# A change to a kernel

A Trainium2 kernel in Tile. Each change is traced through the code before it is run; then its result is given, and at the end why.

## The inputs

The reference program's inputs, by name, type and shape:

~~~text
x: float32 [8, 112, 512]
ctx_512: float32 [8, 375, 128]
L0_attn_Wq: float32 [512, 512]
L0_attn_bq: float32 [512]
L0_attn_Wk: float32 [512, 512]
L0_attn_bk: float32 [512]
L0_attn_Wv: float32 [512, 512]
L0_attn_bv: float32 [512]
L0_attn_Wo: float32 [512, 512]
L0_attn_bo: float32 [512]
L0_xattn_Wq: float32 [512, 512]
L0_xattn_Wkv_expand: float32 [1024, 128]
L0_xattn_Wout: float32 [512, 512]
L0_ffn_w_gating: float32 [2, 512, 2048]
L0_ffn_w_linear: float32 [2048, 512]
~~~

## The kernel

This version passes the check below.

~~~python
from contextlib import ExitStack
import concourse.bass as bass
import concourse.tile as tile
from concourse import bass_utils, mybir
from concourse.masks import make_identity
from concourse._compat import with_exitstack
F32 = mybir.dt.float32
FR = mybir.dt.float32r
BF = mybir.dt.bfloat16
F8 = mybir.dt.float8e4
I32 = mybir.dt.int32
AF = mybir.ActivationFunctionType
ALU = mybir.AluOpType
PSUM = bass.MemoryType.PSUM
B = 8
S = 112
D = 512
H = 16
DH = 32
NC_ = 4
GB = 4
NG = B // GB
GT = GB * S
HID = 2048
NH = HID // 128
SCALE = 1.0 / 32.0 ** 0.5
NEG = -1.0e30
BIG = 3.0e38
EPS = 1e-5
@with_exitstack
def kernel_body(
    ctx: ExitStack,
    tc: tile.TileContext,
    x, ctxT, Wq, bq, bqs, Wk, bk, bks, Wv, bv, Wo, bo,
    xWqT, WkvT, WoutT, wgat, wlin, cosT, sinT, cmask, out,
):
    nc = tc.nc
    const = ctx.enter_context(tc.tile_pool(name="const", bufs=1))
    wpool = ctx.enter_context(tc.tile_pool(name="w", bufs=1))
    wst = ctx.enter_context(tc.tile_pool(name="wst", bufs=2))
    act = ctx.enter_context(tc.tile_pool(name="act", bufs=1))
    sb = ctx.enter_context(tc.tile_pool(name="sb", bufs=2))
    small = ctx.enter_context(tc.tile_pool(name="small", bufs=4))
    p_s = ctx.enter_context(tc.tile_pool(name="p_s", bufs=1, space=PSUM))
    p_m = ctx.enter_context(tc.tile_pool(name="p_m", bufs=4, space=PSUM))
    ident = const.tile([128, 128], F32, name="ident")
    make_identity(nc, ident)
    x_sb = act.tile([S, B, D], F32, name="x_sb")
    for b in range(B):
        nc.sync.dma_start(out=x_sb[:, b, :], in_=x[b])
    def load_split(name, src, shape, bufs_tag, bufs):
        hi = wpool.tile(shape, FR, tag=bufs_tag + "h", name=name + "h", bufs=bufs)
        lo = wpool.tile(shape, FR, tag=bufs_tag + "l", name=name + "l", bufs=bufs)
        nc.gpsimd.dma_start(out=hi, in_=src)
        for c in range(4):
            st = wst.tile([128, 512], F32, tag="wst", name=name + f"s{c}")
            if len(shape) == 3:
                hs, ls, ss = hi[:, c, :], lo[:, c, :], src[:, c, :]
            else:
                w = shape[1] // 4
                sl = slice(c * w, (c + 1) * w)
                hs, ls, ss = hi[:, sl], lo[:, sl], src[:, sl]
                st = st[:, :w]
            nc.sync.dma_start(out=st, in_=ss)
            nc.vector.tensor_tensor(ls, st, hs.bitcast(F32), ALU.subtract)
        return hi, lo
    def wload(name, w):
        return load_split(name, w.rearrange("(c p) n -> p c n", p=128), [128, 4, 512], "w", 4)
    def col4(name, v):
        t = const.tile([128, 4], F32, name=name)
        nc.sync.dma_start(out=t, in_=v.rearrange("(c p) -> p c", p=128), allow_slow_non_contiguous=True)
        return t
    wq = wload("wq", Wq)
    wk = wload("wk", Wk)
    cos = const.tile([128, S], F32, name="cos")
    nc.sync.dma_start(out=cos, in_=cosT)
    sin = const.tile([128, S], F32, name="sin")
    nc.sync.dma_start(out=sin, in_=sinT)
    mask = const.tile([S, S], F32, name="mask")
    nc.sync.dma_start(out=mask, in_=cmask)
    bq_t = col4("bq_t", bq)
    bqs_t = col4("bqs_t", bqs)
    bk_t = col4("bk_t", bk)
    bks_t = col4("bks_t", bks)
    bv_t = const.tile([S, D], F32, name="bv_t")
    nc.sync.dma_start(out=bv_t, in_=bv.rearrange("(o n) -> o n", o=1).broadcast_to([S, D]))
    bo_t = const.tile([S, D], F32, name="bo_t")
    nc.sync.dma_start(out=bo_t, in_=bo.rearrange("(o n) -> o n", o=1).broadcast_to([S, D]))
    wv = wload("wv", Wv)
    wo = wload("wo", Wo)
    def layernorm(b, name):
        xb = x_sb[:, b, :]
        st = small.tile([S, 6], F32, tag="st", name=f"st{name}")
        nc.vector.bn_stats(st, xb)
        mv = small.tile([S, 2], F32, tag="mv", name=f"mv{name}")
        nc.vector.bn_aggr(mv, st)
        v = small.tile([S, 1], F32, tag="v", name=f"v{name}")
        nc.vector.tensor_scalar(v, mv[:, 1:2], EPS, None, ALU.add)
        sh = small.tile([S, 1], I32, tag="sh", name=f"sh{name}")
        nc.vector.tensor_scalar(sh, v.bitcast(I32), 1, None, ALU.logical_shift_right)
        yi = small.tile([S, 1], I32, tag="yi", name=f"yi{name}")
        nc.vector.tensor_scalar(yi, sh, -1.0, float(0x5F3759DF), ALU.mult, ALU.add)
        y = yi.bitcast(F32)
        for i in range(3):
            t = small.tile([S, 1], F32, tag="nt", name=f"nt{name}{i}")
            nc.vector.scalar_tensor_tensor(t, y, v, y, ALU.mult, ALU.mult)
            u = small.tile([S, 1], F32, tag="nu", name=f"nu{name}{i}")
            nc.vector.tensor_scalar(u, t, -0.5, 1.5, ALU.mult, ALU.add)
            y2 = small.tile([S, 1], F32, tag="ny", name=f"ny{name}{i}")
            nc.vector.tensor_tensor(y2, y, u, ALU.mult)
            y = y2
        xn = sb.tile([S, D], F32, tag="xn", name=f"xn{name}")
        nc.vector.tensor_scalar(xn, xb, mv[:, 0:1], y, ALU.subtract, ALU.mult)
        ps = p_m.tile([128, 4, S], F32, tag="m", name=f"lt{name}")
        for c in range(4):
            nc.tensor.transpose(ps[:, c, :], xn[:, c * 128 : (c + 1) * 128], ident[:S, :S])
        return ps
    def split_evac(hi, lo, src):
        nc.scalar.copy(hi, src)
        nc.vector.tensor_tensor(lo, src, hi.bitcast(F32), ALU.subtract)
    def mm3(ps, pairs):
        n = len(pairs) * 3
        i = 0
        for (lh, ll), (rh, rl) in pairs:
            for a, r in ((lh, rh), (lh, rl), (ll, rh)):
                nc.tensor.matmul(out=ps, lhsT=a, rhs=r, start=(i == 0), stop=(i == n - 1))
                i += 1
    def xnT_tiles(g, name):
        hi = act.tile([128, 4, GT], FR, tag="xnh", name=f"xh{name}{g}")
        lo = act.tile([128, 4, GT], FR, tag="xnl", name=f"xl{name}{g}")
        return hi, lo
    def proj_fm(w, xn, m, name):
        ps = p_m.tile([128, GT], F32, tag="m", name=name)
        mm3(ps, [((w[0][:, c, m * 128 : (m + 1) * 128], w[1][:, c, m * 128 : (m + 1) * 128]),
                  (xn[0][:, c, :], xn[1][:, c, :])) for c in range(4)])
        return ps
    cosb = cos.unsqueeze(1).broadcast_to([128, GB, S])
    sinb = sin.unsqueeze(1).broadcast_to([128, GB, S])
    swap = [i ^ 1 for i in range(32)]
    def rope_evac(dst, ps, b1, b2, name):
        psv = ps.rearrange("p (b s) -> p b s", b=GB)
        dv = dst.rearrange("p (b s) -> p b s", b=GB)
        sh = sb.tile([128, GB, S], F32, tag="rsh", name=f"rsh{name}")
        nc.vector.stream_shuffle(sh.rearrange("p b s -> p (b s)"), ps, swap)
        nc.vector.scalar_tensor_tensor(dv, psv, b1, cosb, ALU.add, ALU.mult)
        t2 = sb.tile([128, GB, S], F32, tag="rt2", name=f"rt2{name}")
        nc.vector.scalar_tensor_tensor(t2, sh, b2, sinb, ALU.add, ALU.mult)
        nc.vector.tensor_tensor(dv, dv, t2, ALU.add)
    s_ps = p_s.tile([S, 4, 512], F32, name="s_ps")
    def attention(q, k, v, boff, bi, name):
        ts = slice(boff * S, (boff + 1) * S)
        nm = small.tile([S, H], F32, tag="nm", name=f"nm{name}")
        l = small.tile([S, H], F32, tag="l", name=f"l{name}")
        av = p_m.tile([128, 4, S], F32, tag="m", name=f"av{name}")
        for c in range(4):
            sm = sb.tile([S, 4, S], F32, tag="sm", name=f"sm{name}{c}", bufs=2)
            for r in range(4):
                rs = slice(r * 32, (r + 1) * 32)
                nc.tensor.matmul(out=s_ps[:, r, c * S : (c + 1) * S], lhsT=q[rs, c, ts], rhs=k[rs, c, ts],
                                 start=True, stop=True)
            for r in range(4):
                h = c * 4 + r
                nc.vector.tensor_tensor_reduce(
                    sm[:, r, :], s_ps[:, r, c * S : (c + 1) * S], mask, -SCALE, BIG,
                    ALU.add, ALU.min, nm[:, h : h + 1])
                nc.scalar.activation(sm[:, r, :], sm[:, r, :], AF.Exp, bias=nm[:, h : h + 1],
                                     scale=-1.0, accum_out=l[:, h : h + 1])
            pt = p_m.tile([S, 4, S], F32, tag="m", name=f"pt{name}{c}")
            for r in range(4):
                nc.tensor.transpose(pt[:, r, :], sm[:, r, :], ident[:S, :S])
            pts = sb.tile([S, 4, S], F32, tag="pts", name=f"pts{name}{c}", bufs=2)
            if c % 2 == 0:
                nc.scalar.copy(pts, pt)
            else:
                nc.vector.tensor_copy(pts, pt)
            for r in range(4):
                h = c * 4 + r
                nc.tensor.matmul(out=av[r * 32 : (r + 1) * 32, c, :], lhsT=v[:, h * 32 : (h + 1) * 32],
                                 rhs=pts[:, r, :], start=True, stop=True)
        rl = small.tile([S, H], F32, tag="rl", name=f"rl{name}")
        nc.vector.reciprocal(rl, l)
        rb = p_m.tile([128, 4, S], F32, tag="m", name=f"rb{name}")
        rlx = sb.tile([S, H, DH], F32, tag="rlx", name=f"rlx{name}", bufs=1)
        nc.gpsimd.tensor_copy(rlx, rl.unsqueeze(2).broadcast_to([S, H, DH]))
        for c in range(4):
            nc.tensor.transpose(rb[:, c, :], rlx[:, c * 4 : c * 4 + 4, :].rearrange("p h d -> p (h d)"), ident[:S, :S])
        rbs = sb.tile([128, 4, S], F32, tag="rbs", name=f"rbs{name}")
        nc.scalar.copy(rbs, rb)
        ot = rbs
        nc.vector.tensor_tensor(ot, av, rbs, ALU.mult)
        oh = sb.tile([128, 4, S], FR, tag="oh", name=f"oh{name}")
        ol = sb.tile([128, 4, S], FR, tag="ol", name=f"ol{name}")
        split_evac(oh, ol, ot)
        return oh, ol
    def out_proj(w, o, b, name):
        ps = p_m.tile([S, D], F32, tag="m", name=name)
        mm3(ps, [((o[0][:, c, :], o[1][:, c, :]), (w[0][:, c, :], w[1][:, c, :])) for c in range(4)])
        nc.vector.tensor_tensor(x_sb[:, b, :], ps, x_sb[:, b, :], ALU.add)
    def ln_group(g, name):
        xn = xnT_tiles(g, name)
        for j in range(GB):
            ps = layernorm(g * GB + j, f"{name}{g}_{j}")
            sl = slice(j * S, (j + 1) * S)
            split_evac(xn[0][:, :, sl], xn[1][:, :, sl], ps)
        return xn
    def qk_tiles(g, name):
        q = act.tile([128, 4, GT], F32, tag="q", name=f"q{name}{g}", bufs=1)
        k = act.tile([128, 4, GT], F32, tag="k", name=f"k{name}{g}", bufs=1)
        return q, k
    qkv = []
    for g in range(NG):
        xn = ln_group(g, "a")
        q, k = qk_tiles(g, "a")
        for m in range(4):
            rope_evac(q[:, m, :], proj_fm(wq, xn, m, f"pq{g}{m}"), bq_t[:, m : m + 1], bqs_t[:, m : m + 1], f"q{g}{m}")
            rope_evac(k[:, m, :], proj_fm(wk, xn, m, f"pk{g}{m}"), bk_t[:, m : m + 1], bks_t[:, m : m + 1], f"k{g}{m}")
        vs = []
        for j in range(GB):
            ps = p_m.tile([S, D], F32, tag="m", name=f"pv{g}{j}")
            sl = slice(j * S, (j + 1) * S)
            mm3(ps, [((xn[0][:, c, sl], xn[1][:, c, sl]), (wv[0][:, c, :], wv[1][:, c, :])) for c in range(4)])
            v = act.tile([S, D], F32, tag="v", name=f"v{g}{j}", bufs=4)
            nc.vector.tensor_tensor(v, ps, bv_t, ALU.add)
            vs.append(v)
            b = g * GB + j
            nc.gpsimd.tensor_tensor(x_sb[:, b, :], x_sb[:, b, :], bo_t, ALU.add)
        for j in range(GB):
            b = g * GB + j
            o = attention(q, k, vs[j], j, b, f"a{b}")
            out_proj(wo, o, b, f"po{b}")
    wxq = wload("wxq", xWqT)
    wkv = load_split("wkv", WkvT, [128, 1024], "wkv", 1)
    wxo = wload("wxo", WoutT)
    ch = act.tile([128, GT], FR, tag="ch", name="ch", bufs=1)
    cl = act.tile([128, GT], FR, tag="cl", name="cl", bufs=1)
    for g in range(NG):
        cf = sb.tile([128, GT], F32, tag="cf", name=f"cf{g}", bufs=1)
        for t, eng in ((ch, nc.gpsimd), (cf, nc.sync)):
            eng.dma_start(out=t.rearrange("p (b s) -> p b s", b=GB),
                          in_=ctxT[:, g * GB : (g + 1) * GB, 0:S])
        nc.vector.tensor_tensor(cl, cf, ch.bitcast(F32), ALU.subtract)
        q, k = qk_tiles(g, "x")
        for m in range(4):
            ps = p_m.tile([128, GT], F32, tag="m", name=f"xk{g}{m}")
            sl = slice(m * 128, (m + 1) * 128)
            mm3(ps, [((wkv[0][:, sl], wkv[1][:, sl]), (ch, cl))])
            nc.scalar.copy(k[:, m, :], ps)
        vs = []
        for j in range(GB):
            ps = p_m.tile([S, D], F32, tag="m", name=f"xv{g}{j}")
            sl = slice(j * S, (j + 1) * S)
            mm3(ps, [((ch[:, sl], cl[:, sl]), (wkv[0][:, 512:], wkv[1][:, 512:]))])
            v = act.tile([S, D], F32, tag="v", name=f"xvs{g}{j}", bufs=4)
            nc.scalar.copy(v, ps)
            vs.append(v)
        xn = ln_group(g, "x")
        for m in range(4):
            nc.scalar.copy(q[:, m, :], proj_fm(wxq, xn, m, f"xq{g}{m}"))
        for j in range(GB):
            b = g * GB + j
            o = attention(q, k, vs[j], j, b, f"x{b}")
            out_proj(wxo, o, b, f"xo{b}")
    wg = wpool.tile([128, 2, 4, HID], F8, tag="fwg", name="wg")
    for i in range(2):
        nc.gpsimd.dma_start(out=wg[:, i, :, :], in_=wgat[i].rearrange("(c p) n -> p c n", p=128))
    wl = wpool.tile([128, NH, D], F8, tag="fwl", name="wl")
    nc.gpsimd.dma_start(out=wl, in_=wlin.rearrange("(c p) n -> p c n", p=128))
    for g in range(NG):
        x8 = act.tile([128, 4, GT], F8, tag="x8", name=f"x8{g}")
        for j in range(GB):
            ps = layernorm(g * GB + j, f"f{g}_{j}")
            nc.vector.tensor_copy(x8[:, :, j * S : (j + 1) * S], ps, saturate=True)
        a8 = act.tile([128, NH, GT], F8, tag="q", name=f"a8{g}", bufs=1)
        for m in range(NH):
            ms = slice(m * 128, (m + 1) * 128)
            pss = []
            for i in range(2):
                ps = p_m.tile([128, GT], F32, tag="m", name=f"ff{g}{m}{i}")
                for c in range(4):
                    nc.tensor.matmul(out=ps, lhsT=wg[:, i, c, ms], rhs=x8[:, c, :], start=(c == 0), stop=(c == 3))
                pss.append(ps)
            gb = sb.tile([128, GT], BF, tag="gb", name=f"gb{g}{m}")
            nc.scalar.copy(gb, pss[0])
            gl = sb.tile([128, GT], BF, tag="gl", name=f"gl{g}{m}")
            nc.scalar.activation(gl, gb, AF.Gelu_apprx_tanh)
            fb = sb.tile([128, GT], BF, tag="fb", name=f"fb{g}{m}")
            nc.vector.tensor_copy(fb, pss[1])
            ab = sb.tile([128, GT], BF, tag="ab", name=f"ab{g}{m}")
            nc.vector.tensor_tensor(ab, gl, fb, ALU.mult)
            nc.vector.tensor_copy(a8[:, m, :], ab, saturate=True)
        for j in range(GB):
            b = g * GB + j
            ps = p_m.tile([S, D], F32, tag="m", name=f"fo{b}")
            for m in range(NH):
                nc.tensor.matmul(out=ps, lhsT=a8[:, m, j * S : (j + 1) * S], rhs=wl[:, m, :],
                                 start=(m == 0), stop=(m == NH - 1))
            ob = sb.tile([S, D], BF, tag="ob", name=f"ob{b}")
            nc.scalar.copy(ob, ps)
            nc.vector.tensor_tensor(x_sb[:, b, :], x_sb[:, b, :], ob, ALU.add)
            nc.sync.dma_start(out=out[b], in_=x_sb[:, b, :])
_NAMES = ["x", "ctxT", "Wq", "bq", "bqs", "Wk", "bk", "bks", "Wv", "bv", "Wo", "bo",
          "xWqT", "WkvT", "WoutT", "wgat", "wlin", "cosT", "sinT", "cmask"]
def kernel(**inputs):
    import numpy as np
    import concourse.bacc as _bacc
    import concourse.tile as _tile
    from concourse.bass_utils import run_bass_kernel_spmd as _run
    pos = np.arange(S, dtype=np.float32)[None, :]
    exps = -np.arange(0, DH, 2, dtype=np.float32) / np.float32(DH)
    thetas = np.repeat(np.power(np.float32(10000.0), exps).astype(np.float32), 2)
    ang = (thetas[:, None] * pos).astype(np.float32)
    cosT = np.tile(np.cos(ang), (4, 1)).astype(np.float32)
    sgn = np.where(np.arange(DH) % 2 == 0, -1.0, 1.0).astype(np.float32)[:, None]
    sinT = np.tile(np.sin(ang) * sgn, (4, 1)).astype(np.float32)
    cmask = np.where(np.arange(S)[None, :] > np.arange(S)[:, None], NEG, 0.0).astype(np.float32)
    pair = np.arange(D) ^ 1
    i = {k: np.asarray(v) for k, v in inputs.items()}
    vals = {
        "x": i["x"],
        "ctxT": i["ctx_512"].transpose(2, 0, 1),
        "Wq": i["L0_attn_Wq"], "bq": i["L0_attn_bq"], "bqs": i["L0_attn_bq"][pair],
        "Wk": i["L0_attn_Wk"], "bk": i["L0_attn_bk"], "bks": i["L0_attn_bk"][pair],
        "Wv": i["L0_attn_Wv"], "bv": i["L0_attn_bv"], "Wo": i["L0_attn_Wo"], "bo": i["L0_attn_bo"],
        "xWqT": i["L0_xattn_Wq"].T, "WkvT": i["L0_xattn_Wkv_expand"].T, "WoutT": i["L0_xattn_Wout"].T,
        "wgat": i["L0_ffn_w_gating"], "wlin": i["L0_ffn_w_linear"],
        "cosT": cosT, "sinT": sinT, "cmask": cmask,
    }
    nc = _bacc.Bacc("TRN2", target_bir_lowering=False, num_devices=1)
    arrays, args = {}, []
    for n in _NAMES:
        a = np.ascontiguousarray(vals[n])
        arrays[f"in_{n}_dram"] = a
        args.append(nc.dram_tensor(f"in_{n}_dram", a.shape, mybir.dt.from_np(a.dtype), kind="ExternalInput").ap())
    args.append(nc.dram_tensor("out_0_dram", (B, S, D), F32, kind="ExternalOutput").ap())
    with _tile.TileContext(nc) as tc:
        kernel_body(tc, *args)
    r = _run(nc, [arrays], core_ids=[0])
    return r.results[0]["out_0_dram"]
~~~

## The check

Each version is built for the chip and then run in the instruction-level simulator with its race detector on. The run must end, and the outputs must be finite and agree with the reference within bounds. A version can fail by a data race, a semaphore race, a deadlock, NaN or inf, wrong values, a read of memory that it has not written, or a refusal by the build. The simulator fills memory that was never written with NaN and refuses most reads of bytes that still belong to an earlier tile. Tile gives a tile its slot at its first write; tiles of one tag take their slots in the order in which the code first writes them, while other ready work may be reordered; a deadlock over slots is found when the kernel is built.

## Change 1, to the kernel above

~~~diff
--- before.py
+++ after.py
@@ -17,7 +17,6 @@
 D = 512
 H = 16
 DH = 32
-NC_ = 4
 GB = 4
 NG = B // GB
 GT = GB * S
@@ -27,75 +26,77 @@
 NEG = -1.0e30
 BIG = 3.0e38
 EPS = 1e-5
+LT = 2
+LA = 3
 @with_exitstack
 def kernel_body(
     ctx: ExitStack,
     tc: tile.TileContext,
-    x, ctxT, Wq, bq, bqs, Wk, bk, bks, Wv, bv, Wo, bo,
+    x, ctxT, Wq, bq, Wk, bk, Wv, bv, Wo, bo,
     xWqT, WkvT, WoutT, wgat, wlin, cosT, sinT, cmask, out,
 ):
     nc = tc.nc
     const = ctx.enter_context(tc.tile_pool(name="const", bufs=1))
     wpool = ctx.enter_context(tc.tile_pool(name="w", bufs=1))
-    wst = ctx.enter_context(tc.tile_pool(name="wst", bufs=2))
     act = ctx.enter_context(tc.tile_pool(name="act", bufs=1))
     sb = ctx.enter_context(tc.tile_pool(name="sb", bufs=2))
     small = ctx.enter_context(tc.tile_pool(name="small", bufs=4))
-    p_s = ctx.enter_context(tc.tile_pool(name="p_s", bufs=1, space=PSUM))
-    p_m = ctx.enter_context(tc.tile_pool(name="p_m", bufs=4, space=PSUM))
+    p_s = ctx.enter_context(tc.tile_pool(name="p_s", bufs=3, space=PSUM))
+    p_t = ctx.enter_context(tc.tile_pool(name="p_t", bufs=2, space=PSUM))
+    p_av = ctx.enter_context(tc.tile_pool(name="p_av", bufs=1, space=PSUM))
+    p_m = ctx.enter_context(tc.tile_pool(name="p_m", bufs=2, space=PSUM))
     ident = const.tile([128, 128], F32, name="ident")
     make_identity(nc, ident)
     x_sb = act.tile([S, B, D], F32, name="x_sb")
-    for b in range(B):
+    def load_x(b):
         nc.sync.dma_start(out=x_sb[:, b, :], in_=x[b])
-    def load_split(name, src, shape, bufs_tag, bufs):
-        hi = wpool.tile(shape, FR, tag=bufs_tag + "h", name=name + "h", bufs=bufs)
-        lo = wpool.tile(shape, FR, tag=bufs_tag + "l", name=name + "l", bufs=bufs)
-        nc.gpsimd.dma_start(out=hi, in_=src)
+    def split_w(hi, lo, src, name, eng, n):
+        st = sb.tile([128, 512], F32, tag="wst", name=name, bufs=3)
+        st = st[:, :n]
+        nc.sync.dma_start(out=st, in_=src)
+        nc.scalar.copy(hi, st)
+        eng.tensor_tensor(lo, st, hi.bitcast(F32), ALU.subtract)
+    def wload(name, w, engs):
+        hi = wpool.tile([128, 4, 512], FR, tag="wh", name=name + "h", bufs=4)
+        lo = wpool.tile([128, 4, 512], FR, tag="wl", name=name + "l", bufs=4)
         for c in range(4):
-            st = wst.tile([128, 512], F32, tag="wst", name=name + f"s{c}")
-            if len(shape) == 3:
-                hs, ls, ss = hi[:, c, :], lo[:, c, :], src[:, c, :]
-            else:
-                w = shape[1] // 4
-                sl = slice(c * w, (c + 1) * w)
-                hs, ls, ss = hi[:, sl], lo[:, sl], src[:, sl]
-                st = st[:, :w]
-            nc.sync.dma_start(out=st, in_=ss)
-            nc.vector.tensor_tensor(ls, st, hs.bitcast(F32), ALU.subtract)
+            split_w(hi[:, c, :], lo[:, c, :], w[c * 128 : (c + 1) * 128, :], f"{name}s{c}", engs[c % len(engs)], 512)
         return hi, lo
-    def wload(name, w):
-        return load_split(name, w.rearrange("(c p) n -> p c n", p=128), [128, 4, 512], "w", 4)
-    def col4(name, v):
-        t = const.tile([128, 4], F32, name=name)
-        nc.sync.dma_start(out=t, in_=v.rearrange("(c p) -> p c", p=128), allow_slow_non_contiguous=True)
+    V, G = nc.vector, nc.gpsimd
+    for b in range(GB):
+        load_x(b)
+    def constload(name, src, shape):
+        t = const.tile(shape, F32, name=name)
+        nc.scalar.dma_start(out=t, in_=src)
         return t
-    wq = wload("wq", Wq)
-    wk = wload("wk", Wk)
-    cos = const.tile([128, S], F32, name="cos")
-    nc.sync.dma_start(out=cos, in_=cosT)
-    sin = const.tile([128, S], F32, name="sin")
-    nc.sync.dma_start(out=sin, in_=sinT)
-    mask = const.tile([S, S], F32, name="mask")
-    nc.sync.dma_start(out=mask, in_=cmask)
-    bq_t = col4("bq_t", bq)
-    bqs_t = col4("bqs_t", bqs)
-    bk_t = col4("bk_t", bk)
-    bks_t = col4("bks_t", bks)
+    cos = constload("cos", cosT, [128, S])
+    sin = constload("sin", sinT, [128, S])
+    mask = constload("mask", cmask, [S, S])
+    bq_t = constload("bq_t", bq, [128, 4])
+    bk_t = constload("bk_t", bk, [128, 4])
+    wq = wload("wq", Wq, [V, G])
+    wk = wload("wk", Wk, [V, G])
     bv_t = const.tile([S, D], F32, name="bv_t")
-    nc.sync.dma_start(out=bv_t, in_=bv.rearrange("(o n) -> o n", o=1).broadcast_to([S, D]))
+    nc.scalar.dma_start(out=bv_t, in_=bv.rearrange("(o n) -> o n", o=1).broadcast_to([S, D]))
     bo_t = const.tile([S, D], F32, name="bo_t")
-    nc.sync.dma_start(out=bo_t, in_=bo.rearrange("(o n) -> o n", o=1).broadcast_to([S, D]))
-    wv = wload("wv", Wv)
-    wo = wload("wo", Wo)
-    def layernorm(b, name):
+    nc.scalar.dma_start(out=bo_t, in_=bo.rearrange("(o n) -> o n", o=1).broadcast_to([S, D]))
+    wv = wload("wv", Wv, [V, G])
+    for b in range(GB, B):
+        load_x(b)
+    W = {}
+    flags = set()
+    def wait(flag):
+        while flag not in flags:
+            yield None
+    def ln_stats(b, name):
         xb = x_sb[:, b, :]
         st = small.tile([S, 6], F32, tag="st", name=f"st{name}")
         nc.vector.bn_stats(st, xb)
         mv = small.tile([S, 2], F32, tag="mv", name=f"mv{name}")
         nc.vector.bn_aggr(mv, st)
+        g = nc.gpsimd
         v = small.tile([S, 1], F32, tag="v", name=f"v{name}")
-        nc.vector.tensor_scalar(v, mv[:, 1:2], EPS, None, ALU.add)
+        g.tensor_scalar(v, mv[:, 1:2], EPS, None, ALU.add)
         sh = small.tile([S, 1], I32, tag="sh", name=f"sh{name}")
         nc.vector.tensor_scalar(sh, v.bitcast(I32), 1, None, ALU.logical_shift_right)
         yi = small.tile([S, 1], I32, tag="yi", name=f"yi{name}")
@@ -103,182 +104,167 @@
         y = yi.bitcast(F32)
         for i in range(3):
             t = small.tile([S, 1], F32, tag="nt", name=f"nt{name}{i}")
-            nc.vector.scalar_tensor_tensor(t, y, v, y, ALU.mult, ALU.mult)
+            g.tensor_tensor(t, y, y, ALU.mult)
+            t2 = small.tile([S, 1], F32, tag="nt2", name=f"nq{name}{i}")
+            g.tensor_tensor(t2, t, v, ALU.mult)
             u = small.tile([S, 1], F32, tag="nu", name=f"nu{name}{i}")
-            nc.vector.tensor_scalar(u, t, -0.5, 1.5, ALU.mult, ALU.add)
+            g.tensor_scalar(u, t2, -0.5, 1.5, ALU.mult, ALU.add)
             y2 = small.tile([S, 1], F32, tag="ny", name=f"ny{name}{i}")
-            nc.vector.tensor_tensor(y2, y, u, ALU.mult)
+            g.tensor_tensor(y2, y, u, ALU.mult)
             y = y2
-        xn = sb.tile([S, D], F32, tag="xn", name=f"xn{name}")
+        xn = sb.tile([S, D], F32, tag="xn", name=f"xn{name}", bufs=3)
         nc.vector.tensor_scalar(xn, xb, mv[:, 0:1], y, ALU.subtract, ALU.mult)
-        ps = p_m.tile([128, 4, S], F32, tag="m", name=f"lt{name}")
+        return xn
+    def ln_transpose(xn, name):
+        ps = p_m.tile([128, 512], F32, tag="m", name=f"lt{name}")
+        psv = ps[:, : 4 * S].rearrange("p (c s) -> p c s", c=4)
         for c in range(4):
-            nc.tensor.transpose(ps[:, c, :], xn[:, c * 128 : (c + 1) * 128], ident[:S, :S])
-        return ps
+            nc.tensor.transpose(psv[:, c, :], xn[:, c * 128 : (c + 1) * 128], ident[:S, :S])
+        return psv
     def split_evac(hi, lo, src):
         nc.scalar.copy(hi, src)
         nc.vector.tensor_tensor(lo, src, hi.bitcast(F32), ALU.subtract)
-    def mm3(ps, pairs):
+    def mm3(ps, pairs, cost):
         n = len(pairs) * 3
         i = 0
         for (lh, ll), (rh, rl) in pairs:
             for a, r in ((lh, rh), (lh, rl), (ll, rh)):
                 nc.tensor.matmul(out=ps, lhsT=a, rhs=r, start=(i == 0), stop=(i == n - 1))
                 i += 1
-    def xnT_tiles(g, name):
-        hi = act.tile([128, 4, GT], FR, tag="xnh", name=f"xh{name}{g}")
-        lo = act.tile([128, 4, GT], FR, tag="xnl", name=f"xl{name}{g}")
-        return hi, lo
+            yield 3 * cost
+    xn_t = {}
+    def xn_tiles(key):
+        if key not in xn_t:
+            hi = act.tile([128, 4, GT], FR, tag="xnh", name=f"xh{key[0]}{key[1]}", bufs=1)
+            lo = act.tile([128, 4, GT], FR, tag="xnl", name=f"xl{key[0]}{key[1]}", bufs=1)
+            xn_t[key] = (hi, lo)
+        return xn_t[key]
+    def ln_finish(kind, b, xn):
+        g, j = divmod(b, GB)
+        sl = slice(j * S, (j + 1) * S)
+        psv = ln_transpose(xn, f"{kind}{b}")
+        if kind == "f":
+            if ("f", g) not in xn_t:
+                xn_t["f", g] = act.tile([128, 4, GT], F8, tag="x8", name=f"x8{g}", bufs=2)
+            nc.vector.tensor_copy(xn_t["f", g][:, :, sl], psv, saturate=True)
+        else:
+            t = xn_tiles((kind, g))
+            split_evac(t[0][:, :, sl], t[1][:, :, sl], psv)
+        if j == GB - 1:
+            flags.add(("ln", kind, g))
     def proj_fm(w, xn, m, name):
-        ps = p_m.tile([128, GT], F32, tag="m", name=name)
-        mm3(ps, [((w[0][:, c, m * 128 : (m + 1) * 128], w[1][:, c, m * 128 : (m + 1) * 128]),
-                  (xn[0][:, c, :], xn[1][:, c, :])) for c in range(4)])
+        ps = p_m.tile([128, 512], F32, tag="m", name=name)[:, :GT]
+        ms = slice(m * 128, (m + 1) * 128)
+        yield from mm3(ps, [((w[0][:, c, ms], w[1][:, c, ms]), (xn[0][:, c, :], xn[1][:, c, :])) for c in range(4)], 187)
         return ps
     cosb = cos.unsqueeze(1).broadcast_to([128, GB, S])
     sinb = sin.unsqueeze(1).broadcast_to([128, GB, S])
-    swap = [i ^ 1 for i in range(32)]
-    def rope_evac(dst, ps, b1, b2, name):
-        psv = ps.rearrange("p (b s) -> p b s", b=GB)
-        dv = dst.rearrange("p (b s) -> p b s", b=GB)
-        sh = sb.tile([128, GB, S], F32, tag="rsh", name=f"rsh{name}")
-        nc.vector.stream_shuffle(sh.rearrange("p b s -> p (b s)"), ps, swap)
-        nc.vector.scalar_tensor_tensor(dv, psv, b1, cosb, ALU.add, ALU.mult)
-        t2 = sb.tile([128, GB, S], F32, tag="rt2", name=f"rt2{name}")
-        nc.vector.scalar_tensor_tensor(t2, sh, b2, sinb, ALU.add, ALU.mult)
-        nc.vector.tensor_tensor(dv, dv, t2, ALU.add)
-    s_ps = p_s.tile([S, 4, 512], F32, name="s_ps")
-    def attention(q, k, v, boff, bi, name):
-        ts = slice(boff * S, (boff + 1) * S)
-        nm = small.tile([S, H], F32, tag="nm", name=f"nm{name}")
-        l = small.tile([S, H], F32, tag="l", name=f"l{name}")
-        av = p_m.tile([128, 4, S], F32, tag="m", name=f"av{name}")
-        for c in range(4):
-            sm = sb.tile([S, 4, S], F32, tag="sm", name=f"sm{name}{c}", bufs=2)
-            for r in range(4):
-                rs = slice(r * 32, (r + 1) * 32)
-                nc.tensor.matmul(out=s_ps[:, r, c * S : (c + 1) * S], lhsT=q[rs, c, ts], rhs=k[rs, c, ts],
-                                 start=True, stop=True)
-            for r in range(4):
-                h = c * 4 + r
-                nc.vector.tensor_tensor_reduce(
-                    sm[:, r, :], s_ps[:, r, c * S : (c + 1) * S], mask, -SCALE, BIG,
-                    ALU.add, ALU.min, nm[:, h : h + 1])
-                nc.scalar.activation(sm[:, r, :], sm[:, r, :], AF.Exp, bias=nm[:, h : h + 1],
-                                     scale=-1.0, accum_out=l[:, h : h + 1])
-            pt = p_m.tile([S, 4, S], F32, tag="m", name=f"pt{name}{c}")
-            for r in range(4):
-                nc.tensor.transpose(pt[:, r, :], sm[:, r, :], ident[:S, :S])
-            pts = sb.tile([S, 4, S], F32, tag="pts", name=f"pts{name}{c}", bufs=2)
-            if c % 2 == 0:
-                nc.scalar.copy(pts, pt)
-            else:
-                nc.vector.tensor_copy(pts, pt)
-            for r in range(4):
-                h = c * 4 + r
-                nc.tensor.matmul(out=av[r * 32 : (r + 1) * 32, c, :], lhsT=v[:, h * 32 : (h + 1) * 32],
-                                 rhs=pts[:, r, :], start=True, stop=True)
-        rl = small.tile([S, H], F32, tag="rl", name=f"rl{name}")
-        nc.vector.reciprocal(rl, l)
-        rb = p_m.tile([128, 4, S], F32, tag="m", name=f"rb{name}")
-        rlx = sb.tile([S, H, DH], F32, tag="rlx", name=f"rlx{name}", bufs=1)
-        nc.gpsimd.tensor_copy(rlx, rl.unsqueeze(2).broadcast_to([S, H, DH]))
-        for c in range(4):
-            nc.tensor.transpose(rb[:, c, :], rlx[:, c * 4 : c * 4 + 4, :].rearrange("p h d -> p (h d)"), ident[:S, :S])
-        rbs = sb.tile([128, 4, S], F32, tag="rbs", name=f"rbs{name}")
-        nc.scalar.copy(rbs, rb)
-        ot = rbs
-        nc.vector.tensor_tensor(ot, av, rbs, ALU.mult)
-        oh = sb.tile([128, 4, S], FR, tag="oh", name=f"oh{name}")
-        ol = sb.tile([128, 4, S], FR, tag="ol", name=f"ol{name}")
-        split_evac(oh, ol, ot)
-        return oh, ol
-    def out_proj(w, o, b, name):
-        ps = p_m.tile([S, D], F32, tag="m", name=name)
-        mm3(ps, [((o[0][:, c, :], o[1][:, c, :]), (w[0][:, c, :], w[1][:, c, :])) for c in range(4)])
-        nc.vector.tensor_tensor(x_sb[:, b, :], ps, x_sb[:, b, :], ALU.add)
-    def ln_group(g, name):
-        xn = xnT_tiles(g, name)
-        for j in range(GB):
-            ps = layernorm(g * GB + j, f"{name}{g}_{j}")
-            sl = slice(j * S, (j + 1) * S)
-            split_evac(xn[0][:, :, sl], xn[1][:, :, sl], ps)
-        return xn
-    def qk_tiles(g, name):
-        q = act.tile([128, 4, GT], F32, tag="q", name=f"q{name}{g}", bufs=1)
-        k = act.tile([128, 4, GT], F32, tag="k", name=f"k{name}{g}", bufs=1)
-        return q, k
-    qkv = []
-    for g in range(NG):
-        xn = ln_group(g, "a")
-        q, k = qk_tiles(g, "a")
-        for m in range(4):
-            rope_evac(q[:, m, :], proj_fm(wq, xn, m, f"pq{g}{m}"), bq_t[:, m : m + 1], bqs_t[:, m : m + 1], f"q{g}{m}")
-            rope_evac(k[:, m, :], proj_fm(wk, xn, m, f"pk{g}{m}"), bk_t[:, m : m + 1], bks_t[:, m : m + 1], f"k{g}{m}")
-        vs = []
-        for j in range(GB):
-            ps = p_m.tile([S, D], F32, tag="m", name=f"pv{g}{j}")
-            sl = slice(j * S, (j + 1) * S)
-            mm3(ps, [((xn[0][:, c, sl], xn[1][:, c, sl]), (wv[0][:, c, :], wv[1][:, c, :])) for c in range(4)])
-            v = act.tile([S, D], F32, tag="v", name=f"v{g}{j}", bufs=4)
-            nc.vector.tensor_tensor(v, ps, bv_t, ALU.add)
-            vs.append(v)
-            b = g * GB + j
-            nc.gpsimd.tensor_tensor(x_sb[:, b, :], x_sb[:, b, :], bo_t, ALU.add)
+    def rope_evac(dst, ps, bias, name):
+        qr = sb.tile([128, GB, S], F32, tag="qr", name=f"qr{name}")
+        nc.scalar.activation(qr.rearrange("p b s -> p (b s)"), ps, AF.Identity, bias=bias)
+        qs = sb.tile([128, GB, S], F32, tag="qs", name=f"qs{name}")
+        qp = qr.rearrange("(h two) b s -> h two (b s)", two=2)
+        sp = qs.rearrange("(h two) b s -> h two (b s)", two=2)
+        nc.sync.dma_start(out=sp[:, 0, :], in_=qp[:, 1, :])
+        nc.sync.dma_start(out=sp[:, 1, :], in_=qp[:, 0, :])
+        nc.vector.tensor_tensor(qr, qr, cosb, ALU.mult)
+        nc.gpsimd.tensor_tensor(qs, qs, sinb, ALU.mult)
+        nc.vector.tensor_tensor(dst.rearrange("p (b s) -> p b s", b=GB), qr, qs, ALU.add)
+    QK = {}
+    VT = {}
+    def qk_tiles(kind, g):
+        QK[kind, g] = tuple(
+            act.tile([128, 4, GT], F32, tag=t, name=f"{t}{kind}{g}", bufs=2) for t in ("q", "k"))
+        return QK[kind, g]
+    def v_tile(kind, b):
+        VT[kind, b] = act.tile([S, D], F32, tag="v", name=f"v{kind}{b}", bufs=8)
+        return VT[kind, b]
+    def self_qkv(g):
         for j in range(GB):
             b = g * GB + j
-            o = attention(q, k, vs[j], j, b, f"a{b}")
-            out_proj(wo, o, b, f"po{b}")
-    wxq = wload("wxq", xWqT)
-    wkv = load_split("wkv", WkvT, [128, 1024], "wkv", 1)
-    wxo = wload("wxo", WoutT)
-    ch = act.tile([128, GT], FR, tag="ch", name="ch", bufs=1)
-    cl = act.tile([128, GT], FR, tag="cl", name="cl", bufs=1)
-    for g in range(NG):
-        cf = sb.tile([128, GT], F32, tag="cf", name=f"cf{g}", bufs=1)
-        for t, eng in ((ch, nc.gpsimd), (cf, nc.sync)):
-            eng.dma_start(out=t.rearrange("p (b s) -> p b s", b=GB),
-                          in_=ctxT[:, g * GB : (g + 1) * GB, 0:S])
-        nc.vector.tensor_tensor(cl, cf, ch.bitcast(F32), ALU.subtract)
-        q, k = qk_tiles(g, "x")
+            ln_finish("a", b, ln_stats(b, f"a{b}"))
+            nc.gpsimd.tensor_tensor(x_sb[:, b, :], x_sb[:, b, :], bo_t, ALU.add)
+            yield 400
+        xn = xn_tiles(("a", g))
+        q, k = qk_tiles("a", g)
         for m in range(4):
-            ps = p_m.tile([128, GT], F32, tag="m", name=f"xk{g}{m}")
+            for w, bias, dst, n in ((wq, bq_t, q, "q"), (wk, bk_t, k, "k")):
+                ps = yield from proj_fm(w, xn, m, f"p{n}{g}{m}")
+                rope_evac(dst[:, m, :], ps, bias[:, m : m + 1], f"{n}{g}{m}")
+        for j in range(GB):
+            ps = p_m.tile([128, 512], F32, tag="m", name=f"pv{g}{j}")[:S, :]
+            sl = slice(j * S, (j + 1) * S)
+            yield from mm3(ps, [((xn[0][:, c, sl], xn[1][:, c, sl]), (wv[0][:, c, :], wv[1][:, c, :])) for c in range(4)], 213)
+            nc.vector.tensor_tensor(v_tile("a", g * GB + j), ps, bv_t, ALU.add)
+        flags.add(("qkv", "a", g))
+    def cross_kv(g):
+        wkv = W["kv"]
+        ch = act.tile([128, GT], FR, tag="ch", name=f"ch{g}", bufs=1)
+        cl = act.tile([128, GT], FR, tag="cl", name=f"cl{g}", bufs=1)
+        st = sb.tile([128, 512], F32, tag="wst", name=f"cs{g}", bufs=3)[:, :GT]
+        nc.sync.dma_start(out=st.rearrange("p (b s) -> p b s", b=GB), in_=ctxT[:, g * GB : (g + 1) * GB, 0:S])
+        nc.scalar.copy(ch, st)
+        nc.gpsimd.tensor_tensor(cl, st, ch.bitcast(F32), ALU.subtract)
+        q, k = qk_tiles("x", g)
+        for m in range(4):
+            ps = p_m.tile([128, 512], F32, tag="m", name=f"xk{g}{m}")[:, :GT]
             sl = slice(m * 128, (m + 1) * 128)
-            mm3(ps, [((wkv[0][:, sl], wkv[1][:, sl]), (ch, cl))])
+            yield from mm3(ps, [((wkv[0][:, sl], wkv[1][:, sl]), (ch, cl))], 187)
             nc.scalar.copy(k[:, m, :], ps)
-        vs = []
         for j in range(GB):
-            ps = p_m.tile([S, D], F32, tag="m", name=f"xv{g}{j}")
+            ps = p_m.tile([128, 512], F32, tag="m", name=f"xv{g}{j}")[:S, :]
             sl = slice(j * S, (j + 1) * S)
-            mm3(ps, [((ch[:, sl], cl[:, sl]), (wkv[0][:, 512:], wkv[1][:, 512:]))])
-            v = act.tile([S, D], F32, tag="v", name=f"xvs{g}{j}", bufs=4)
-            nc.scalar.copy(v, ps)
-            vs.append(v)
-        xn = ln_group(g, "x")
+            yield from mm3(ps, [((ch[:, sl], cl[:, sl]), (wkv[0][:, 512:], wkv[1][:, 512:]))], 213)
+            nc.scalar.copy(v_tile("x", g * GB + j), ps)
+    def cross_q(g):
+        xn = xn_tiles(("x", g))
+        q, _ = QK["x", g]
         for m in range(4):
-            nc.scalar.copy(q[:, m, :], proj_fm(wxq, xn, m, f"xq{g}{m}"))
-        for j in range(GB):
-            b = g * GB + j
-            o = attention(q, k, vs[j], j, b, f"x{b}")
-            out_proj(wxo, o, b, f"xo{b}")
-    wg = wpool.tile([128, 2, 4, HID], F8, tag="fwg", name="wg")
-    for i in range(2):
-        nc.gpsimd.dma_start(out=wg[:, i, :, :], in_=wgat[i].rearrange("(c p) n -> p c n", p=128))
-    wl = wpool.tile([128, NH, D], F8, tag="fwl", name="wl")
-    nc.gpsimd.dma_start(out=wl, in_=wlin.rearrange("(c p) n -> p c n", p=128))
-    for g in range(NG):
-        x8 = act.tile([128, 4, GT], F8, tag="x8", name=f"x8{g}")
-        for j in range(GB):
-            ps = layernorm(g * GB + j, f"f{g}_{j}")
-            nc.vector.tensor_copy(x8[:, :, j * S : (j + 1) * S], ps, saturate=True)
-        a8 = act.tile([128, NH, GT], F8, tag="q", name=f"a8{g}", bufs=1)
+            ps = yield from proj_fm(W["xq"], xn, m, f"xq{g}{m}")
+            nc.scalar.copy(q[:, m, :], ps)
+        flags.add(("qkv", "x", g))
+    def load_kv():
+        hi = wpool.tile([128, 1024], FR, name="wkvh")
+        lo = wpool.tile([128, 1024], FR, name="wkvl")
+        for c in range(2):
+            sl = slice(c * 512, (c + 1) * 512)
+            split_w(hi[:, sl], lo[:, sl], WkvT[:, sl], f"wkvs{c}", G, 512)
+        W["kv"] = hi, lo
+        return
+        yield
+    def load_w(key, w):
+        W[key] = wload("w" + key, w, [G])
+        return
+        yield
+    def load_ffn_gate():
+        t = []
+        for i, tag in enumerate(("wh", "wl")):
+            wg = wpool.tile([128, 4, HID], F8, tag=tag, name=f"wg{i}", bufs=4)
+            nc.gpsimd.dma_start(out=wg, in_=wgat[i].rearrange("(c p) n -> p c n", p=128))
+            t.append(wg)
+        W["g"] = t
+        return
+        yield
+    def load_ffn_lin():
+        wl = wpool.tile([128, NH, D], F8, tag="wh", name="wlin", bufs=4)
+        nc.gpsimd.dma_start(out=wl, in_=wlin.rearrange("(c p) n -> p c n", p=128))
+        W["l"] = wl
+        return
+        yield
+    A8 = {}
+    def ffn1(g):
+        x8 = xn_t["f", g]
+        a8 = act.tile([128, NH, GT], F8, tag="q", name=f"a8{g}", bufs=2)
+        A8[g] = a8
         for m in range(NH):
             ms = slice(m * 128, (m + 1) * 128)
             pss = []
             for i in range(2):
-                ps = p_m.tile([128, GT], F32, tag="m", name=f"ff{g}{m}{i}")
+                ps = p_m.tile([128, 512], F32, tag="m", name=f"ff{g}{m}{i}")[:, :GT]
                 for c in range(4):
-                    nc.tensor.matmul(out=ps, lhsT=wg[:, i, c, ms], rhs=x8[:, c, :], start=(c == 0), stop=(c == 3))
+                    nc.tensor.matmul(out=ps, lhsT=W["g"][i][:, c, ms], rhs=x8[:, c, :], start=(c == 0), stop=(c == 3))
                 pss.append(ps)
+                yield 4 * 187
             gb = sb.tile([128, GT], BF, tag="gb", name=f"gb{g}{m}")
             nc.scalar.copy(gb, pss[0])
             gl = sb.tile([128, GT], BF, tag="gl", name=f"gl{g}{m}")
@@ -288,17 +274,156 @@
             ab = sb.tile([128, GT], BF, tag="ab", name=f"ab{g}{m}")
             nc.vector.tensor_tensor(ab, gl, fb, ALU.mult)
             nc.vector.tensor_copy(a8[:, m, :], ab, saturate=True)
+    def ffn2(g):
         for j in range(GB):
             b = g * GB + j
-            ps = p_m.tile([S, D], F32, tag="m", name=f"fo{b}")
+            ps = p_m.tile([128, 512], F32, tag="m", name=f"fo{b}")[:S, :]
             for m in range(NH):
-                nc.tensor.matmul(out=ps, lhsT=a8[:, m, j * S : (j + 1) * S], rhs=wl[:, m, :],
+                nc.tensor.matmul(out=ps, lhsT=A8[g][:, m, j * S : (j + 1) * S], rhs=W["l"][:, m, :],
                                  start=(m == 0), stop=(m == NH - 1))
+                if m % 4 == 3:
+                    yield 4 * 213
             ob = sb.tile([S, D], BF, tag="ob", name=f"ob{b}")
             nc.scalar.copy(ob, ps)
             nc.vector.tensor_tensor(x_sb[:, b, :], x_sb[:, b, :], ob, ALU.add)
             nc.sync.dma_start(out=out[b], in_=x_sb[:, b, :])
-_NAMES = ["x", "ctxT", "Wq", "bq", "bqs", "Wk", "bk", "bks", "Wv", "bv", "Wo", "bo",
+    def attention_lane():
+        chunks = [(kd, b, c) for kd, g in (("a", 0), ("a", 1), ("x", 0), ("x", 1))
+                  for b in range(g * GB, (g + 1) * GB) for c in range(4)]
+        n = len(chunks)
+        P, NM, L, AV, PT = {}, {}, {}, {}, {}
+        later = []
+        def at(i, f):
+            later.append((i, f))
+        def scores(i, half):
+            kd, b, c = chunks[i]
+            g, j = divmod(b, GB)
+            q, k = QK[kd, g]
+            ts = slice(j * S, (j + 1) * S)
+            if half == 0:
+                P[i] = sb.tile([S, 4, S], F32, tag="sm", name=f"sm{i}", bufs=LT + 2)
+                NM[i] = small.tile([S, 4], F32, tag="nm", name=f"nm{i}")
+                L[i] = small.tile([S, 4], F32, tag="l", name=f"l{i}")
+            for r in (0, 1) if half == 0 else (2, 3):
+                rs = slice(r * 32, (r + 1) * 32)
+                ps = p_s.tile([S, 512], F32, tag="s", name=f"s{i}_{r}")[:, :S]
+                nc.tensor.matmul(out=ps, lhsT=q[rs, c, ts], rhs=k[rs, c, ts], start=True, stop=True)
+                p = P[i][:, r, :]
+                nc.vector.tensor_tensor_reduce(p, ps, mask, -SCALE, BIG, ALU.add, ALU.min, NM[i][:, r : r + 1])
+                nc.scalar.activation(p, p, AF.Exp, bias=NM[i][:, r : r + 1], scale=-1.0, accum_out=L[i][:, r : r + 1])
+            if half == 1:
+                rl = small.tile([S, 4], F32, tag="rl", name=f"rl{i}")
+                nc.vector.reciprocal(rl, L[i])
+                nc.gpsimd.tensor_tensor(P[i], P[i], rl.unsqueeze(2).broadcast_to([S, 4, S]), ALU.mult)
+        def transposes(i):
+            ps = p_t.tile([S, 512], F32, tag="t", name=f"pt{i}")[:, : 4 * S].rearrange("p (r s) -> p r s", r=4)
+            for r in range(4):
+                nc.tensor.transpose(ps[:, r, :], P[i][:, r, :], ident[:S, :S])
+            PT[i] = sb.tile([S, 4, S], F32, tag="pts", name=f"pts{i}", bufs=2)
+            if i % 2 == 0:
+                nc.scalar.copy(PT[i], ps)
+            else:
+                nc.vector.tensor_copy(PT[i], ps)
+        def attn_v(i):
+            kd, b, c = chunks[i]
+            v = VT[kd, b]
+            if c == 0:
+                AV[b] = p_av.tile([128, 512], F32, tag="av", name=f"av{kd}{b}")[:, : 4 * S].rearrange("p (c s) -> p c s", c=4)
+            for r in range(4):
+                h = c * 4 + r
+                nc.tensor.matmul(out=AV[b][r * 32 : (r + 1) * 32, c, :], lhsT=v[:, h * 32 : (h + 1) * 32],
+                                 rhs=PT[i][:, r, :], start=True, stop=True)
+            if c == 3:
+                oh = sb.tile([128, 4, S], FR, tag="oh", name=f"oh{kd}{b}")
+                ol = sb.tile([128, 4, S], FR, tag="ol", name=f"ol{kd}{b}")
+                split_evac(oh, ol, AV[b])
+                at(i + LA + 1, lambda: out_proj(kd, b, oh, ol))
+        def out_proj(kd, b, oh, ol):
+            w = wo if kd == "a" else W["xo"]
+            ps = p_m.tile([128, 512], F32, tag="m", name=f"o{kd}{b}")[:S, :]
+            yield from mm3(ps, [((oh[:, c, :], ol[:, c, :]), (w[0][:, c, :], w[1][:, c, :])) for c in range(4)], 213)
+            nc.vector.tensor_tensor(x_sb[:, b, :], ps, x_sb[:, b, :], ALU.add)
+            nk = "x" if kd == "a" else "f"
+            xn = ln_stats(b, f"{nk}{b}")
+            at(cur[0] + 2, lambda: lnf(nk, b, xn))
+        def lnf(nk, b, xn):
+            if nk == "x":
+                yield from wait(("qkv", "a", 1) if b < GB else ("qkv", "x", 0))
+            ln_finish(nk, b, xn)
+            yield 400
+        cur = [0]
+        i = 0
+        while i < n + LA or later:
+            cur[0] = i
+            if i < n:
+                kd, b, _ = chunks[i]
+                while ("qkv", kd, b // GB) not in flags:
+                    yield None
+                scores(i, 0)
+                yield 374
+                scores(i, 1)
+                yield 374
+            if 0 <= i - LT < n:
+                transposes(i - LT)
+                yield 373
+            if 0 <= i - LA < n:
+                attn_v(i - LA)
+                yield 280
+            due = [t for t in later if t[0] <= i]
+            for t in due:
+                later.remove(t)
+                yield from t[1]()
+            flags.add(("step", i))
+            i += 1
+    def fill_lane():
+        yield from self_qkv(1)
+        yield from load_w("xq", xWqT)
+        yield from load_kv()
+        yield from wait(("step", 15 + LA))
+        yield from cross_kv(0)
+        yield from wait(("ln", "x", 0))
+        yield from cross_q(0)
+        yield from load_w("xo", WoutT)
+        yield from load_ffn_gate()
+        yield from wait(("step", 31 + LA))
+        yield from cross_kv(1)
+        yield from wait(("ln", "x", 1))
+        yield from cross_q(1)
+        yield from load_ffn_lin()
+        yield from wait(("ln", "f", 0))
+        yield from ffn1(0)
+        yield from ffn2(0)
+        yield from wait(("ln", "f", 1))
+        yield from ffn1(1)
+        yield from ffn2(1)
+    for _ in self_qkv(0):
+        pass
+    wo = wload("wo", Wo, [G])
+    lanes = [attention_lane(), fill_lane()]
+    done = [0.0, 0.0]
+    alive = [True, True]
+    RATIO = 0.9
+    stuck = 0
+    while any(alive):
+        first = 0 if (alive[0] and (not alive[1] or done[0] * RATIO <= done[1])) else 1
+        moved = False
+        for k in (first, 1 - first):
+            if not alive[k]:
+                continue
+            try:
+                c = next(lanes[k])
+            except StopIteration:
+                alive[k] = False
+                moved = True
+                break
+            if c is not None:
+                done[k] += c
+                moved = True
+                break
+            done[k] = max(done[k], done[1 - k] * (RATIO if k == 1 else 1 / RATIO))
+        stuck = 0 if moved else stuck + 1
+        assert stuck < 4, "lanes wait for each other"
+_NAMES = ["x", "ctxT", "Wq", "bq", "Wk", "bk", "Wv", "bv", "Wo", "bo",
           "xWqT", "WkvT", "WoutT", "wgat", "wlin", "cosT", "sinT", "cmask"]
 def kernel(**inputs):
     import numpy as np
@@ -313,13 +438,12 @@
     sgn = np.where(np.arange(DH) % 2 == 0, -1.0, 1.0).astype(np.float32)[:, None]
     sinT = np.tile(np.sin(ang) * sgn, (4, 1)).astype(np.float32)
     cmask = np.where(np.arange(S)[None, :] > np.arange(S)[:, None], NEG, 0.0).astype(np.float32)
-    pair = np.arange(D) ^ 1
     i = {k: np.asarray(v) for k, v in inputs.items()}
     vals = {
         "x": i["x"],
         "ctxT": i["ctx_512"].transpose(2, 0, 1),
-        "Wq": i["L0_attn_Wq"], "bq": i["L0_attn_bq"], "bqs": i["L0_attn_bq"][pair],
-        "Wk": i["L0_attn_Wk"], "bk": i["L0_attn_bk"], "bks": i["L0_attn_bk"][pair],
+        "Wq": i["L0_attn_Wq"], "bq": i["L0_attn_bq"].reshape(4, 128).T,
+        "Wk": i["L0_attn_Wk"], "bk": i["L0_attn_bk"].reshape(4, 128).T,
         "Wv": i["L0_attn_Wv"], "bv": i["L0_attn_bv"], "Wo": i["L0_attn_Wo"], "bo": i["L0_attn_bo"],
         "xWqT": i["L0_xattn_Wq"].T, "WkvT": i["L0_xattn_Wkv_expand"].T, "WoutT": i["L0_xattn_Wout"].T,
         "wgat": i["L0_ffn_w_gating"], "wlin": i["L0_ffn_w_linear"],
~~~

### Trace

1. The diff, hunk by hunk.
 - Constants: `NC_` goes; `LT = 2`, `LA = 3` come in.
 - Signature: `bqs`, `bks` go.
 - PSUM pools: `p_s` 3, `p_t` 2, `p_av` 1, `p_m` 2.
 - Weight loads: `split_w` stages through tag "wst" (3) with `nc.scalar.copy`; `wh`/`wl` have 4 slots each.
 - `constload` sends constants through the scalar queue.
 - `ln_stats`: small arithmetic moves to gpsimd; `xn` gets 3 slots.
 - `rope_evac`: the shuffle becomes two partition-swapping DMAs.
 - `q`, `k` get 2 slots, `v` 8; FFN weights move into `wh`/`wl`.
 - Attention becomes a software pipeline with early normalisation, interleaved with `fill_lane` by generators.
 - Host: `bq`, `bk` are reshaped to (4,128) and transposed.

2. Banks. 3 + 2 + 1 + 2 = 8, all of them one-bank tiles. The old `s_ps` gave each of the four row tiles its own bank; can two row tiles now meet in one? Each `ps = p_s.tile([S, 512]...)` is a separate tile. The fourth score tile takes a slot only after the `tensor_tensor_reduce` that read its predecessor, so the earlier matmul has ended. The Trainium skill's PSUM page forbids different row tiles in one bank at the same time; the slot release keeps them apart. In `AV[b]` the four outputs sit in four quadrants and each is a single `start=True` matmul, so no open accumulation loses its bits.

3. SBUF in bytes per partition, small tiles taken at 32.
 - const: 512 + 3·448 + 2·32 + 2·2048 = 6016.
 - w: 8·8192 + 2·4096 = 73728. `wg` (4·2048·1) and `wlin` (16·512·1) are 8192 as well.
 - act: 16384 + 14336 + 3584 + 28672 + 16384 + 3584 = 82944.
 - sb: wst 6144, xn 6144, qr/qs 7168, sm 7168, pts 3584, oh/ol 7168, four BF tags 7168, ob 2048 = 46592.
 - small: 12 tags · 4 · 32 = 1536.
 Sum 210816, against about 208 KiB. The same count for the old code is 6080 + 98304 + 4096 + 58624 + 42240 + 1792 = 211136, which builds. The new total is smaller.

4. Names in `constload`: five live tiles come from one variable `t` with one buffer. Do they share a slot? The old `col4` made four live tiles the same way with `name=name`, so the name separates them. `load_kv` names `hi` and `lo` uniquely too.

5. Rope. `qr` = projection + bias on ScalarE, an SBUF write from PSUM. `sp[:, 0, :]` takes odd rows and `sp[:, 1, :]` takes even rows, 64 partitions each, so all 128 rows of `qs` are written before the gpsimd multiply. The stride of two partitions is in dim 0, which is where the DMA takes partitions from. `nc.vector.tensor_tensor(qr, qr, cosb...)` overwrites the DMA source; Tile records that write-after-read. Bias is added before the swap, which equals the old `bqs`. Host column m holds `bq[m*128+p]`, matching `bias[:, m : m + 1]`.

6. Gpsimd operands: `ln_stats`, `split_w`, `P[i]` times `rl` and `qs` times `sinb` are all SBUF. The integer shift stays on VectorE. PSUM sources go to scalar or vector only.

7. Weight slots in first-write order: `wh` wq, wk, wv, wo, xq, xo, wg0, wlin; `wl` the same up to xo, then wg1. xq, xo and wg replace wq, wk, wv, whose last readers are in `self_qkv(1)`, which `fill_lane` finishes first. wlin replaces wo: its last reader is `out_proj` of self batch 7 at step 31 + 4 = 35. `load_ffn_lin` follows the wait on `("ln", "x", 1)`, set by `lnf` at step 37. Ordered.

8. Is `W["xo"]` present when first used? `cross_q(0)` adds `("qkv","x",0)` and, without a yield, control falls through `load_w("xo")` and `load_ffn_gate` to the wait on step 34. The first cross chunk, 32, needs that flag, so the entry exists.

9. Activation slots. v: x0–x3 replace a0–a3, last read by `attn_v(15)` at step 18; the wait is step 15 + 3. x4–x7 replace a4–a7, last read at step 34; the wait is step 34. q/k: the x0 pair replaces a0 after score chunk 15; x1 replaces a1 after chunk 31. `a8` for group 0 replaces q of x0 after `("ln","f",0)`, reached beyond chunk 47. `xnh` has one slot: `lnf` waits for `("qkv","a",1)` or `("qkv","x",0)`, after the last readers are written.

10. Do the lanes block each other? Fill waits for step 18, then for `("ln","x",0)`: `out_proj` of batch 3 at step 19, `lnf` at 21. The attention lane may stop at batch 4's `lnf`, step 25, for `("qkv","x",0)`; `cross_q(0)` needs nothing further from it. Chunk 32 follows that flag; chunk 48 needs `cross_q(1)`, fed by step 37. At the end: chunk 63 gives `attn_v` at 66, `out_proj` at 67, `lnf` at 69, and `or later` keeps the loop alive. The assert is not met.

11. Attention buffers. `sm` lives from step i to i + 2: three of 4 slots. `pts` for chunk i − 2 is made before chunk i − 3 is consumed: two live of two. `AV` is evacuated at c = 3 before the next batch's c = 0. `xn` holds one for a later transpose plus transient ones: 3 suffice.

12. `p_m` with two slots is the tight place. In `ffn1`, ff0 is finished and held across a yield, `out_proj` may open a second tile and yield mid-chain, and then ff1 wants a third slot. Is this a cycle? ff0's release is `nc.scalar.copy(gb, pss[0])`, written after ff1, but it depends only on ff0. The remaining `out_proj` matmuls are not first writes and depend on nothing in ff1. Ready work may pass the waiting tile, so either frees a slot. The same holds when `ln_transpose` arrives with ff0 and ff1 both open. No cycle forms.

13. Values. `P` multiplied by the reciprocal of its row sum before the transpose equals the old division after P·V. `L` is written by four accumulating activations before `reciprocal`. The diagonal is never masked, so the sum is above zero. Newton steps compute y·y·v, the same quantity; the `bo` add comes after the statistics that read `x_sb`.

14. Forecast: no fault was found. The riskiest new access is the third `p_m` tile in step 12, closed by `nc.scalar.copy(gb, pss[0])` depending only on `pss[0]`; next is the partition-strided DMA in step 5. A pass is expected, with leftover risk in slot scheduling.

Verdict before the run: it passes the check (chance of passing: 77 in 100).

### Result

The version passed the check.

## Why change 1 passed

A near version deadlocked:

~~~text
DeadlockException: Deadlock detected!
Tile xhx0_1247 (needed by I-1249, InstTensorCopy from kernel.py::122) is waiting for a slot of tag 'xnh' of pool 'act' (bufs=1); all of that tag's slots are held by xha1_642.
Tile wg0_2328 (needed by I-2329, InstDMACopy from kernel.py::240) is waiting for a slot of tag 'wh' of pool 'w' (bufs=4); all of that tag's slots are held by woh_572, wvh_142, wxoh_2310, wxqh_1682.
Tile wg1_2330 (needed by I-2331, InstDMACopy from kernel.py::240) is waiting for a slot of tag 'wl' of pool 'w' (bufs=4); all of that tag's slots are held by wol_573, wvl_143, wxol_2311, wxql_1683.
[cut]
~~~

From that version to this one:

~~~diff
--- before.py
+++ after.py
@@ -86,4 +86,7 @@
     W = {}
     flags = set()
+    def wait(flag):
+        while flag not in flags:
+            yield None
     def ln_stats(b, name):
         xb = x_sb[:, b, :]
@@ -343,6 +346,8 @@
             nk = "x" if kd == "a" else "f"
             xn = ln_stats(b, f"{nk}{b}")
-            at(b and cur[0] + 2 or cur[0] + 2, lambda: lnf(nk, b, xn))
+            at(cur[0] + 2, lambda: lnf(nk, b, xn))
         def lnf(nk, b, xn):
+            if nk == "x":
+                yield from wait(("qkv", "a", 1) if b < GB else ("qkv", "x", 0))
             ln_finish(nk, b, xn)
             yield 400
@@ -371,11 +376,9 @@
             flags.add(("step", i))
             i += 1
-    def wait(flag):
-        while flag not in flags:
-            yield None
     def fill_lane():
         yield from self_qkv(1)
         yield from load_w("xq", xWqT)
         yield from load_kv()
+        yield from wait(("step", 15 + LA))
         yield from cross_kv(0)
         yield from wait(("ln", "x", 0))
@@ -383,5 +386,5 @@
         yield from load_w("xo", WoutT)
         yield from load_ffn_gate()
-        yield from wait(("step", 34))
+        yield from wait(("step", 31 + LA))
         yield from cross_kv(1)
         yield from wait(("ln", "x", 1))
@@ -401,4 +404,5 @@
     alive = [True, True]
     RATIO = 0.9
+    stuck = 0
     while any(alive):
         first = 0 if (alive[0] and (not alive[1] or done[0] * RATIO <= done[1])) else 1
@@ -418,5 +422,6 @@
                 break
             done[k] = max(done[k], done[1 - k] * (RATIO if k == 1 else 1 / RATIO))
-        assert moved or not any(alive), "lanes wait for each other"
+        stuck = 0 if moved else stuck + 1
+        assert stuck < 4, "lanes wait for each other"
 _NAMES = ["x", "ctxT", "Wq", "bq", "Wk", "bk", "Wv", "bv", "Wo", "bo",
           "xWqT", "WkvT", "WoutT", "wgat", "wlin", "cosT", "sinT", "cmask"]
~~~

The most fragile point is tag `xnh`/`xnl`, `bufs=1`. `ln_finish` for an "x" batch first writes the next group's tile, and that tile gets the slot only when the old tile's last reader is done.

Batch 0's `out_proj` falls at step 7 and its `lnf` at step 9. By the yielded costs the attention lane has then done about 15 000 units, while `self_qkv(1)` takes 29 776. Without a guard, `xhx0` is therefore first written in code before the remaining matmuls that read `xha1`.

The near version did this: `xhx0_1247` waits while "all of that tag's slots are held by xha1_642". The likely rest of the circle is that layernorm-transpose tiles hold the two `p_m` slots until their evacuation can write `xhx0`, while the remaining group-1 projections need those slots; the message is cut before it shows this. `wg0` waiting on `wvh_142` is a likely consequence, since `wv` is read by the same unfinished `self_qkv(1)`.

The new line `yield from wait(("qkv", "a", 1) if b < GB else ("qkv", "x", 0))` places every reader of the old tile before the new first write. `wait(("step", 15 + LA))` does the same for `q`, `k` and `v` before `cross_kv(0)`; this line alone was not run. The deciding rule, slot at first write and deadlock found at build, is the stated Tile rule; the instance comes from the message.

On a chip. No chip run of this version is shown, and a pass in the simulator leaves that open.

The trace in hindsight. The forecast was right. Step 9 decided it: "`xnh` has one slot: `lnf` waits for" the two flags, "after the last readers are written". Step 10 then showed that the flags are reachable: step 21 for `("ln","x",0)`, step 25 for batch 4's `lnf`, step 37 for the last self batch.

The SBUF sums 210816 and 211136, and steps 18, 34, 35, 67 and 69, recount.

Step 14 ranked the third `p_m` tile first, whereas the near run points at `xnh`. The pass settles, for build and simulator, the slot doubts of steps 9, 11 and 12. Step 12 leaned on Tile letting ready work pass a waiting tile.

To carry over. When two streams of work are interleaved while the code is written, check for each single-buffer tag that the next tile's first write is emitted after every reader of the previous tile, and that the flag enforcing this can be set without the lane that waits on it.
